# Start-up rebalanced between the sync and GpSimd queues: the load of the second input tile, and the order of the table split and the channel index generation

A Trainium2 kernel in raw Bass, reviewed for correctness before it was run.

## The reference

~~~python
import numpy as np
import jax
import jax.numpy as jnp
def _softmax(x, axis=-1):
    return jax.nn.softmax(x, axis=axis)
def _gelu(x):
    return jax.nn.gelu(x, approximate=True)
def _silu(x):
    return jax.nn.silu(x)
def _sigmoid(x):
    return jax.nn.sigmoid(x)
def _layernorm(x, axis=-1, eps=1e-05):
    m = jnp.mean(x, axis=axis, keepdims=True)
    v = jnp.var(x, axis=axis, keepdims=True)
    return (x - m) / jnp.sqrt(v + eps)
def _scatter_add(tgt, idx, src, axis=0):
    return tgt.at[idx].add(src)
def _segment_sum(src, seg, n):
    return jax.ops.segment_sum(src, seg, n)
kernel_name = 'mk_adaln_ffn_d1_seqx_r8_4db4c5'
def setup_inputs(seed: int=0):
    np.random.seed(seed)
    _w = jnp.asarray
    def _rec_inputs():
        import jax
        import jax.numpy as jnp
        _rk = jax.random.key(seed)
        x = -7.109e-05 + 0.9999 * jax.random.normal(jax.random.fold_in(_rk, 1), (64, 32, 512), jnp.float32)
        _lenS = 32 - jax.random.randint(jax.random.fold_in(_rk, 7), (64,), 0, max(1, 32 // 4) + 1, jnp.int32)
        _lenS2 = 32 - jax.random.randint(jax.random.fold_in(_rk, 8), (64,), 0, max(1, 32 // 4) + 1, jnp.int32)
        itok_B_0_15 = jax.random.randint(jax.random.fold_in(_rk, 11), (64,), 0, 16, jnp.int32)
        return (x, itok_B_0_15)
    x, itok_B_0_15 = _rec_inputs()
    def _L0_cond_setup():
        import jax, jax.numpy as jnp
        import numpy as np
        B, C, T = (64, 32, 512)
        S, D = (16, 32)
        key = jax.random.key(seed)
        k1, k2, k3 = jax.random.split(key, 3)
        x = jax.random.normal(k1, (B, C, T), dtype=jnp.float32)
        condition = jax.random.randint(k2, (B,), 0, S, dtype=jnp.int64)
        bound = float(np.sqrt(6.0 / C))
        weights = jax.random.uniform(k3, (S, C, D), dtype=jnp.float32, minval=-bound, maxval=bound)
        return {'x': x, 'condition': condition, 'weights': weights}
    _L0_cond_all = _L0_cond_setup()
    _L0_cond_in = {k: v for k, v in _L0_cond_all.items() if k in ('weights',)}
    del _L0_cond_all
    def _L0_ffn_setup():
        import jax, jax.numpy as jnp
        import numpy as np
        BATCH, TOK, DIM, OUT = (4, 256, 512, 512)
        E, R, TOP_K = (8, 16, 2)
        SCALING = 16.0 / R
        key = jax.random.key(seed)
        ks = jax.random.split(key, 6)
        return {'x': jax.random.normal(ks[0], (BATCH, TOK, DIM), dtype=jnp.float32), 'W_base': jax.random.normal(ks[1], (OUT, DIM), dtype=jnp.float32) / np.sqrt(DIM), 'b_base': jax.random.normal(ks[2], (OUT,), dtype=jnp.float32) * 0.01, 'W_gate': jax.random.normal(ks[3], (E, DIM), dtype=jnp.float32) * 0.01, 'A': jax.random.normal(ks[4], (E, R, DIM), dtype=jnp.float32) / np.sqrt(DIM), 'B': jax.random.normal(ks[5], (OUT, OUT // OUT * R * 0 + R), dtype=jnp.float32)[None].repeat(E, 0) * 0.0 + jax.random.normal(ks[5], (E, OUT, R), dtype=jnp.float32) * 0.02}
    _L0_ffn_all = _L0_ffn_setup()
    _L0_ffn_in = {k: v for k, v in _L0_ffn_all.items() if k in ('W_base', 'b_base', 'W_gate', 'A', 'B')}
    del _L0_ffn_all
    return {'x': x, 'itok_B_0_15': itok_B_0_15, 'L0_cond_weights': _L0_cond_in['weights'], 'L0_ffn_W_base': _L0_ffn_in['W_base'], 'L0_ffn_b_base': _L0_ffn_in['b_base'], 'L0_ffn_W_gate': _L0_ffn_in['W_gate'], 'L0_ffn_A': _L0_ffn_in['A'], 'L0_ffn_B': _L0_ffn_in['B']}
def reference(x, itok_B_0_15, L0_cond_weights, L0_ffn_W_base, L0_ffn_b_base, L0_ffn_W_gate, L0_ffn_A, L0_ffn_B):
    import jax
    import jax.numpy as jnp
    def _L0_cond_ref(x, condition, weights):
        import jax, jax.numpy as jnp
        import numpy as np
        B, C, T = (64, 32, 512)
        S, D = (16, 32)
        W = weights[condition]
        return jnp.einsum('bct,bcd->bdt', x, W)
    def _L0_ffn_ref(x, W_base, b_base, W_gate, A, B):
        import jax, jax.numpy as jnp
        import numpy as np
        BATCH, TOK, DIM, OUT = (4, 256, 512, 512)
        E, R, TOP_K = (8, 16, 2)
        SCALING = 16.0 / R
        result = jnp.einsum('bnd,od->bno', x, W_base) + b_base
        logits = jnp.einsum('bnd,ed->bne', x, W_gate)
        probs = jax.nn.softmax(logits.astype(jnp.float32), axis=-1)
        top_p, top_i = jax.lax.top_k(probs, TOP_K)
        top_p = top_p / jnp.sum(top_p, axis=-1, keepdims=True)
        top_p = top_p.astype(x.dtype)
        route_w = jnp.sum(jax.nn.one_hot(top_i, E, dtype=x.dtype) * top_p[..., None], axis=-2)
        h = jnp.einsum('bnd,erd->bner', x, A)
        hw = h * route_w[..., None]
        delta = jnp.einsum('bner,eor->bno', hw, B)
        return result + delta * SCALING
    x = x + _L0_ffn_ref(_L0_cond_ref(x, itok_B_0_15, L0_cond_weights), L0_ffn_W_base, L0_ffn_b_base, L0_ffn_W_gate, L0_ffn_A, L0_ffn_B)
    return x
_drawn_inputs = setup_inputs
def setup_inputs(seed=0):
    import zlib
    import numpy as np
    out = dict(_drawn_inputs(seed))
    spreads = {}
    factors = {'L0_ffn_b_base': 8.0}
    for name, (base, spread) in spreads.items():
        noise = np.random.default_rng([zlib.crc32(name.encode()), seed]).standard_normal(out[name].shape)
        drawn = base * np.exp(spread * noise) if base else spread * noise
        out[name] = jnp.asarray(drawn.astype(out[name].dtype))
    for name, factor in factors.items():
        out[name] = (out[name] * factor).astype(out[name].dtype)
    return out
~~~

## The kernel before

This version passed the check below.

~~~python
import concourse.bass as bass
from concourse import mybir
from contextlib import ExitStack
def adaln_ffn_kernel(
    nc: bass.Bass,
    x: bass.AP,
    cond: bass.AP,
    cond_w: bass.AP,
    w_all: bass.AP,
    b_lora: bass.AP,
    bias: bass.AP,
    out: bass.AP,
):
    f32 = mybir.dt.float32
    f32r = mybir.dt.float32r
    bf16 = mybir.dt.bfloat16
    i32 = mybir.dt.int32
    u32 = mybir.dt.uint32
    ALU = mybir.AluOpType
    ACT = mybir.ActivationFunctionType
    AXIS = mybir.AxisListType
    P = 128
    BATCHES, C, D = x.shape
    Q = P // C
    TILES = BATCHES // Q
    CHUNKS = D // P
    RANKS = b_lora.shape[0]
    E = w_all.shape[1] - D - RANKS
    R = RANKS // E
    OUT = D
    ROWS = cond_w.shape[0]
    K = ROWS // P
    BASE, H, G = OUT // 2, RANKS // 2, E // 2
    HALF = BASE + H
    ALL = 2 * HALF + E
    SIDE = H + BASE + H + E
    LAST = TILES - 1
    ORDER = [(c, n) for c in range(CHUNKS) for n in range(3)]
    FIRST_ORDER = [(0, 0), (0, 1), (0, 2), (1, 0), (1, 2), (2, 0), (1, 1), (2, 2), (2, 1), (3, 0), (3, 2), (3, 1)]
    SHARED_CHUNK = 1
    STEPS = len(ORDER)
    TURN_AT, LORA_AT = 4, 9
    SECOND_MIX_AT = 4
    TAIL = LAST - 1, LAST
    STEPS_BETWEEN = 8
    TAIL_TURN_AT = 6, 9, 6
    PICKED = 2
    PICK_READY = {(0, 0): 1, (0, K // 2): 2, (1, 0): 3}
    WARM_BEFORE, WARM_BEHIND, WARM_BETWEEN, WARM_AFTER = (512, 512, 512, 256), (512, 512), (128,), ((512,), (128,))
    x_tiles = x.rearrange("(t q) c n -> t (q c) n", q=Q)
    out_tiles = out.rearrange("(t q) c n -> t (q c) n", q=Q)
    batch_cond = cond.rearrange("(q c) t -> c q t", c=C)[0, :, :]
    w_chunks = w_all.rearrange("(c p) n -> c p n", p=P)
    ctx = ExitStack()
    with ctx:
        def sb(name, shape, dt=f32):
            return ctx.enter_context(nc.sbuf_tensor(name, shape, dt))
        def ps(name):
            return ctx.enter_context(nc.psum_tensor(name, [P, 512], f32))
        def sem(name):
            return ctx.enter_context(nc.semaphore(name))
        x_sb = sb("x_sb", [P, TILES, D])
        w_raw = sb("w_raw", [P, CHUNKS, ALL])
        w_hi = sb("w_hi", [P, CHUNKS, ALL], f32r)
        w_lo = sb("w_lo", [P, CHUNKS, ALL], f32r)
        b_raw = sb("b_raw", [P, OUT])
        b_hi = sb("b_hi", [P, OUT], f32r)
        b_lo = sb("b_lo", [P, OUT], f32r)
        bias_sb = sb("bias_sb", [P, OUT])
        ones = nc.const_aps.tensor(1.0, [P, 512], bf16)
        ident = sb("ident", [P, P])
        diag_mask = sb("diag_mask", [P, Q, C])
        channel = sb("channel", [P, 1], i32)
        expert_ids = sb("expert_ids", [P, E])
        first_cond = sb("first_cond", [Q, TILES], i32)
        own_row = sb("own_row", [Q, Q])
        own_cond = sb("own_cond", [Q, PICKED, Q], bf16)
        PARTS = 3
        table = sb("table", [P, PARTS, K, C])
        table_parts = table.ap().bitcast(bf16).rearrange("p s k (d h) -> p s k d h", h=2)[:, :, :, :, 1]
        row_less_channel = sb("row_less_channel", [P, K, C])
        pick = sb("pick", [P, PICKED, K, Q, C], bf16)
        cond_sb = sb("cond_sb", [P, TILES], i32)
        row_ids = sb("row_ids", [P, TILES], i32)
        mixw = sb("mixw", [P, TILES, C])
        mix = [sb(f"mix{i}", [P, Q, C]) for i in range(2)]
        y_hi = [sb(f"y_hi{i}", [P, D], f32r) for i in range(2)]
        y_lo = [sb(f"y_lo{i}", [P, D], f32r) for i in range(2)]
        hw = [sb(f"hw{i}", [P, RANKS]) for i in range(2)]
        hwT_hi = [sb(f"hwT_hi{i}", [P, P], f32r) for i in range(2)]
        hwT_lo = [sb(f"hwT_lo{i}", [P, P], f32r) for i in range(2)]
        top = sb("top", [P, 8])
        top_ids = sb("top_ids", [P, 8], u32)
        one_hot = sb("one_hot", [P, 2, E])
        second = sb("second", [P, 1])
        total = sb("total", [P, 1])
        weight = sb("weight", [P, 1])
        route = sb("route", [P, E])
        y_ps = [ps(f"y_ps{i}") for i in range(2)]
        main_ps = [ctx.enter_context(nc.psum_tensor(f"main_ps{i}", [P, 2, 512], f32)) for i in range(2)]
        hwT_ps = [ps(f"hwT_ps{i}") for i in range(2)]
        cond_ps = main_ps[1][:, 1, 0:PICKED * Q].rearrange("p (t q) -> p t q", t=PICKED)
        picked_ps = [main_ps[t][:, 0, 0:PARTS * C].rearrange("p (s d) -> p s d", s=PARTS) for t in range(PICKED)]
        x_landed = [sem(f"x_landed{t}") for t in range(TILES)]
        mixw_landed = [sem(f"mixw_landed{t}") for t in range(PICKED, TILES)]
        first_cond_landed = sem("first_cond_landed")
        cond_landed = sem("cond_landed")
        table_landed = sem("table_landed")
        w_landed = [sem(f"w_landed{c}") for c in range(CHUNKS)]
        b_landed = sem("b_landed")
        bias_landed = sem("bias_landed")
        own_row_ready = sem("own_row_ready")
        row_less_channel_ready = sem("row_less_channel_ready")
        table_part_ready = sem("table_part_ready")
        channel_ready = sem("channel_ready")
        cleared = sem("cleared")
        mask_cleared = sem("mask_cleared")
        mask_ready = sem("mask_ready")
        experts_ready = sem("experts_ready")
        ident_ready = sem("ident_ready")
        own_cond_ready = sem("own_cond_ready")
        cond_spread = sem("cond_spread")
        pick_ready = sem("pick_ready")
        picked = sem("picked")
        first_mixw_ready = sem("first_mixw_ready")
        rows_ready = sem("rows_ready")
        mix_ready = sem("mix_ready")
        xb_ready = sem("xb_ready")
        w_hi_ready = sem("w_hi_ready")
        w_rest_ready = sem("w_rest_ready")
        w_lo_ready = sem("w_lo_ready")
        b_hi_ready = sem("b_hi_ready")
        b_lo_ready = sem("b_lo_ready")
        first_y_done = sem("first_y_done")
        first_y_hi_ready = sem("first_y_hi_ready")
        first_y_lo_ready = sem("first_y_lo_ready")
        y_done = sem("y_done")
        y_hi_ready = sem("y_hi_ready")
        y_lo_ready = sem("y_lo_ready")
        main_done = sem("main_done")
        top_ready = sem("top_ready")
        ids_ready = sem("ids_ready")
        one_hot_ready = sem("one_hot_ready")
        second_ready = sem("second_ready")
        total_ready = sem("total_ready")
        weight_ready = sem("weight_ready")
        hw_ready = sem("hw_ready")
        hwT_done = sem("hwT_done")
        hwT_hi_ready = sem("hwT_hi_ready")
        hwT_lo_ready = sem("hwT_lo_ready")
        base_done = sem("base_done")
        result_ready = sem("result_ready")
        stored = sem("stored")
        def side_sums(t):
            return main_ps[t % 2][:, 1, 0:SIDE]
        def base_sums(t):
            return [main_ps[t % 2][:, 0, 0:BASE], main_ps[t % 2][:, 1, H:H + BASE]]
        def two_runs(of, step, count):
            first = of[:, 0:count]
            return bass.AP(first.tensor, first.offset, [first.ap[0], [step, 2], [1, count]])
        def first_halves():
            for h, bank in enumerate((y_ps[0], hwT_ps[0])):
                f = slice(h * D // 2, (h + 1) * D // 2)
                yield bank[:, 0:D // 2], y_hi[0][:, f], y_lo[0][:, f]
        block = ctx.enter_context(nc.Block())
        @block.sync
        def _(sp):
            def load_x(t):
                sp.dma_start(x_sb[:, t, :], x_tiles[t, :, :]).then_inc(x_landed[t], 16)
            def load_w(c):
                sp.dma_start(w_raw[:, c, :], w_chunks[c, :, :]).then_inc(w_landed[c], 16)
            sp.dma_start(first_cond[:, :], batch_cond).then_inc(first_cond_landed, 16)
            load_x(0)
            load_w(0)
            load_x(1)
            load_w(1)
            load_w(2)
            load_w(3)
            sp.dma_start(b_raw[:, :], b_lora).then_inc(b_landed, 16)
            load_x(2)
            sp.wait_ge(mixw_landed[0], 16)
            sp.dma_start(bias_sb[:, :], bias.to_broadcast([P, OUT])).then_inc(bias_landed, 16)
            load_x(3)
            for t in range(LAST):
                if t + 4 < TILES:
                    sp.wait_ge(y_done, t + 2)
                    load_x(t + 4)
                sp.wait_ge(result_ready, t + 1)
                sp.dma_start(out_tiles[t, :, :], x_sb[:, t, :]).then_inc(stored, 16)
            sp.wait_ge(result_ready, TILES + 1)
            sp.dma_start(out_tiles[LAST, :, 0:BASE], x_sb[:, LAST, 0:BASE]).then_inc(stored, 16)
            sp.wait_ge(stored, 16 * (TILES + 1))
        @block.gpsimd
        def _(pool):
            pool.memset(own_row[:, :], 0.0).then_inc(cleared, 1)
            pool.wait_ge(cleared, 1)
            pool.affine_select(out=own_row[:, :], in_=own_row[:, :], compare_op=ALU.not_equal,
                               fill=float(C), base=0, pattern=[[-1, Q]], channel_multiplier=1)\
                .then_inc(own_row_ready, 1)
            pool.iota(row_less_channel[:, :, :], [[1, K], [-1, C]], base=0, channel_multiplier=K,
                      allow_small_or_imprecise_dtypes=True).then_inc(row_less_channel_ready, 1)
            pool.wait_ge(own_row_ready, 1)
            pool.wait_ge(row_less_channel_ready, 1)
            for q in range(Q):
                last = pool.iota(channel[q * C:(q + 1) * C, :], [[0, 1]], base=0, channel_multiplier=1)
            last.then_inc(channel_ready, 1)
            pool.wait_ge(channel_ready, 1)
            pool.wait_ge(table_part_ready, 1)
            pool.tensor_tensor(table[:, 2, :, :], table[:, 1, :, :], table_parts[:, 1, :, :],
                               ALU.subtract).then_inc(table_part_ready, 1)
            def gather(t):
                pool.indirect_dma_start(mixw[:, t, :], None, cond_w,
                                        bass.IndirectOffsetOnAxis(row_ids[:, t:t + 1], 0))\
                    .then_inc(mixw_landed[t - PICKED], 16)
            pool.wait_ge(rows_ready, 1)
            gather(2)
            gather(3)
            pool.memset(ident[:, :], 0.0).then_inc(cleared, 1)
            pool.wait_ge(cleared, 2)
            pool.affine_select(out=ident[:, :], in_=ident[:, :], compare_op=ALU.not_equal, fill=1.0,
                               base=0, pattern=[[-1, P]], channel_multiplier=1).then_inc(ident_ready, 1)
            pool.iota(expert_ids[:, :], [[1, E]], base=0, channel_multiplier=0,
                      allow_small_or_imprecise_dtypes=True).then_inc(experts_ready, 1)
            for t in range(4, TILES):
                pool.wait_ge(y_done, t - 2)
                gather(t)
        @block.scalar
        def _(act):
            def split_w(c):
                act.wait_ge(w_landed[c], 16)
                n = slice(0, HALF if c == SHARED_CHUNK else ALL)
                act.activation(w_hi[:, c, n], w_raw[:, c, n], ACT.Copy).then_inc(w_hi_ready, 1)
            def split_y(t):
                act.wait_ge(y_done, t + 1)
                if t >= 2:
                    act.wait_ge(main_done, t - 1)
                act.activation(y_hi[t % 2][:, :], y_ps[t % 2][:, :], ACT.Copy).then_inc(y_hi_ready, 1)
            def exp_second(t):
                act.wait_ge(top_ready, t + 1)
                act.activation(second[:, :], top[:, 0:1], ACT.Exp, bias=top[:, 1:2], scale=-1.0)\
                    .then_inc(second_ready, 1)
            def split_hwT(t):
                act.wait_ge(hwT_done, t + 1)
                if t >= 2:
                    act.wait_ge(base_done, t - 1)
                act.activation(hwT_hi[t % 2][:, :], hwT_ps[t % 2][:, 0:P], ACT.Copy)\
                    .then_inc(hwT_hi_ready, 1)
            act.dma_start(table[:, 0, :, :], cond_w.rearrange("(p k) d -> p k d", k=K)).then_inc(table_landed, 16)
            act.dma_start(cond_sb[:, :], cond).then_inc(cond_landed, 16)
            split_w(0)
            for (y, hi, _), done, ready in zip(first_halves(), (first_y_done, y_done),
                                               (first_y_hi_ready, y_hi_ready)):
                act.wait_ge(done, 1)
                act.activation(hi, y, ACT.Copy).then_inc(ready, 1)
            split_w(1)
            split_w(2)
            split_w(3)
            split_y(1)
            act.wait_ge(b_landed, 16)
            act.activation(b_hi[:, :], b_raw[:, :], ACT.Copy).then_inc(b_hi_ready, 1)
            for t in range(1, TILES):
                exp_second(t - 1)
                if t < LAST:
                    split_y(t + 1)
                split_hwT(t - 1)
            exp_second(LAST)
            split_hwT(LAST)
            act.wait_ge(result_ready, TILES)
            act.dma_start(out_tiles[LAST, :, BASE:OUT], x_sb[:, LAST, BASE:OUT]).then_inc(stored, 16)
        @block.vector
        def _(dve):
            dve.memset(diag_mask[:, :, :], 0.0).then_inc(mask_cleared, 1)
            dve.wait_ge(mask_cleared, 1)
            for q in range(Q):
                last = dve.memset(diag_mask[q * C:(q + 1) * C, q, :], 1.0)
            last.then_inc(mask_ready, 1)
            dve.wait_ge(first_cond_landed, 16)
            dve.wait_ge(own_row_ready, 1)
            dve.tensor_tensor(own_cond[:, :, :], own_row[:, :].unsqueeze(1).to_broadcast([Q, PICKED, Q]),
                              first_cond[:, 0:PICKED].unsqueeze(2).to_broadcast([Q, PICKED, Q]),
                              ALU.mult).then_inc(own_cond_ready, 1)
            dve.wait_ge(table_landed, 16)
            dve.tensor_tensor(table[:, 1, :, :], table[:, 0, :, :], table_parts[:, 0, :, :],
                              ALU.subtract).then_inc(table_part_ready, 1)
            dve.wait_ge(row_less_channel_ready, 1)
            dve.wait_ge(cond_spread, 1)
            def compare(t, rows):
                shape = [P, rows.stop - rows.start, Q, C]
                dve.tensor_tensor(pick[:, t, rows, :, :],
                                  cond_ps[:, t, :].unsqueeze(1).unsqueeze(3).to_broadcast(shape),
                                  row_less_channel[:, rows, :].unsqueeze(2).to_broadcast(shape),
                                  ALU.is_equal).then_inc(pick_ready, 1)
            compare(0, slice(0, K // 2))
            compare(0, slice(K // 2, K))
            compare(1, slice(0, K))
            def select(t):
                if t < PICKED:
                    dve.wait_ge(picked, t + 1)
                    dve.tensor_reduce(mixw[:, t, :], picked_ps[t].rearrange("p s d -> p d s"), AXIS.X, ALU.add)\
                        .then_inc(first_mixw_ready, 1)
                    dve.wait_ge(first_mixw_ready, t + 1)
                    dve.wait_ge(mask_ready, 1)
                else:
                    dve.wait_ge(mixw_landed[t - PICKED], 16)
                if t >= 2:
                    dve.wait_ge(y_done, t - 1)
                dve.tensor_tensor(mix[t % 2][:, :, :],
                                  mixw[:, t, :].unsqueeze(1).to_broadcast([P, Q, C]),
                                  diag_mask[:, :, :], ALU.mult).then_inc(mix_ready, 1)
            def low_w(c):
                dve.wait_ge(w_hi_ready, c + 1)
                dve.tensor_tensor(w_lo[:, c, :], w_raw[:, c, :], w_hi[:, c, :].bitcast(f32),
                                  ALU.subtract).then_inc(w_lo_ready, 1)
            def high_w_rest():
                dve.wait_ge(w_landed[SHARED_CHUNK], 16)
                dve.tensor_copy(w_hi[:, SHARED_CHUNK, HALF:ALL], w_raw[:, SHARED_CHUNK, HALF:ALL])\
                    .then_inc(w_rest_ready, 1)
                dve.wait_ge(w_rest_ready, 1)
            def low_b():
                dve.wait_ge(b_hi_ready, 1)
                dve.tensor_tensor(b_lo[:, :], b_raw[:, :], b_hi[:, :].bitcast(f32), ALU.subtract)\
                    .then_inc(b_lo_ready, 1)
            def low_y(t):
                dve.wait_ge(y_hi_ready, t + 1)
                dve.tensor_tensor(y_lo[t % 2][:, :], y_ps[t % 2][:, :], y_hi[t % 2][:, :].bitcast(f32),
                                  ALU.subtract).then_inc(y_lo_ready, 1)
            def route_tile(t, h, logits):
                dve.wait_ge(main_done, t + 1)
                if t >= 1:
                    dve.wait_ge(second_ready, t)
                dve.max(top[:, :], logits).then_inc(top_ready, 1)
                dve.wait_ge(top_ready, t + 1)
                dve.max_index(top_ids[:, :], top[:, :], logits).then_inc(ids_ready, 1)
                dve.wait_ge(ids_ready, t + 1)
                dve.tensor_tensor(one_hot[:, :, :],
                                  expert_ids[:, :].unsqueeze(1).to_broadcast([P, 2, E]),
                                  top_ids[:, 0:2].unsqueeze(2).to_broadcast([P, 2, E]),
                                  ALU.is_equal).then_inc(one_hot_ready, 1)
                dve.wait_ge(second_ready, t + 1)
                dve.tensor_scalar(total[:, :], second[:, :], 1.0, None, ALU.add).then_inc(total_ready, 1)
                dve.wait_ge(one_hot_ready, t + 1)
                if t >= 1:
                    dve.wait_ge(hw_ready, t)
                dve.scalar_tensor_tensor(out=route[:, :], in0=one_hot[:, 1, :], scalar=second[:, 0:1],
                                         in1=one_hot[:, 0, :], op0=ALU.mult, op1=ALU.add)
                dve.wait_ge(total_ready, t + 1)
                dve.reciprocal(weight[:, :], total[:, :]).then_inc(weight_ready, 1)
                dve.wait_ge(weight_ready, t + 1)
                dve.scalar_tensor_tensor(
                    out=hw[t % 2][:, :].rearrange("p (h e r) -> p h e r", h=2, e=G),
                    in0=h.rearrange("p h (e r) -> p h e r", e=G),
                    scalar=weight[:, 0:1],
                    in1=route[:, :].rearrange("p (h e) -> p h e", h=2).unsqueeze(3).to_broadcast([P, 2, G, R]),
                    op0=ALU.mult, op1=ALU.mult).then_inc(hw_ready, 1)
            def low_hwT(t):
                dve.wait_ge(hwT_hi_ready, t + 1)
                dve.tensor_tensor(hwT_lo[t % 2][:, :], hwT_ps[t % 2][:, 0:P], hwT_hi[t % 2][:, :].bitcast(f32),
                                  ALU.subtract).then_inc(hwT_lo_ready, 1)
            def add_bias(t):
                if t == 0:
                    dve.wait_ge(bias_landed, 16)
                dve.wait_ge(y_done, t + 1)
                dve.tensor_tensor(x_sb[:, t, :], x_sb[:, t, :], bias_sb[:, :], ALU.add).then_inc(xb_ready, 1)
            def finish(t, sums):
                tile = x_sb[:, t, :].rearrange("p (h n) -> p h n", h=2)
                dve.tensor_tensor(tile, sums, tile, ALU.add).then_inc(result_ready, 1)
            select(0)
            dve.wait_ge(cond_landed, 16)
            dve.wait_ge(channel_ready, 1)
            dve.scalar_tensor_tensor(out=row_ids[:, :], in0=cond_sb[:, :], scalar=float(C),
                                     in1=channel[:, 0:1].to_broadcast([P, TILES]),
                                     op0=ALU.mult, op1=ALU.add).then_inc(rows_ready, 1)
            select(1)
            low_w(0)
            for (y, hi, lo), have, ready in zip(first_halves(), (first_y_hi_ready, y_hi_ready),
                                                (first_y_lo_ready, y_lo_ready)):
                dve.wait_ge(have, 1)
                dve.tensor_tensor(lo, y, hi.bitcast(f32), ALU.subtract).then_inc(ready, 1)
            high_w_rest()
            low_w(1)
            low_w(2)
            low_w(3)
            low_y(1)
            select(2)
            dve.wait_ge(experts_ready, 1)
            def route_tail(t):
                side = side_sums(t)
                route_tile(t, two_runs(side, H + BASE, H), side[:, SIDE - E:SIDE])
            for t in range(1, LAST):
                before = main_ps[(t - 1) % 2]
                route_tile(t - 1, before[:, :, BASE:HALF], before[:, 1, HALF:HALF + E])
                if t == 1:
                    low_b()
                if t + 2 < TILES:
                    select(t + 2)
                if t < LAST - 1:
                    low_hwT(t - 1)
                    low_y(t + 1)
                else:
                    low_y(t + 1)
                    low_hwT(t - 1)
                if t < LAST - 2:
                    add_bias(t - 1)
                if t == LAST - 3:
                    add_bias(LAST - 3)
                if t == LAST - 2:
                    add_bias(LAST - 2)
                    add_bias(LAST - 1)
                if t == LAST - 1:
                    add_bias(LAST)
                dve.wait_ge(base_done, t)
                dve.wait_ge(xb_ready, t)
                finish(t - 1, before[:, :, 0:BASE])
            route_tail(LAST - 1)
            low_hwT(LAST - 1)
            route_tail(LAST)
            dve.wait_ge(base_done, LAST)
            dve.wait_ge(xb_ready, TILES)
            finish(LAST - 1, two_runs(main_ps[(LAST - 1) % 2].ap().rearrange("p h n -> p (h n)"), 512 + H, BASE))
            low_hwT(LAST)
            for i, half in enumerate((1, 0)):
                n = slice(half * BASE, (half + 1) * BASE)
                dve.wait_ge(base_done, LAST + i + 1)
                dve.tensor_tensor(x_sb[:, LAST, n], base_sums(LAST)[half], x_sb[:, LAST, n],
                                  ALU.add).then_inc(result_ready, 1)
        @block.tensor
        def _(pe):
            def warm_up(columns):
                for n in columns:
                    pe.matmul(hwT_ps[1][:, 0:n], ones[:, 0:P], ones[:, 0:n], start=True, stop=True)
            def mix_tile(t):
                pe.wait_ge(mix_ready, t + 1)
                pe.wait_ge(x_landed[t], 16)
                if t >= 2:
                    pe.wait_ge(y_lo_ready, t - 1)
                for c in range(CHUNKS):
                    f = slice(c * P, (c + 1) * P)
                    dst = y_ps[t % 2][:, f]
                    if t == 0 and c >= CHUNKS // 2:
                        dst = hwT_ps[0][:, (c - CHUNKS // 2) * P:(c - CHUNKS // 2 + 1) * P]
                    last = pe.matmul(dst, x_sb[:, t, f], mix[t % 2][:, :, :], start=True, stop=True)
                    if t == 0 and c == CHUNKS // 2 - 1:
                        last.then_inc(first_y_done, 1)
                last.then_inc(y_done, 1)
            def operands(c, n, t):
                y, w = ((y_hi, w_hi), (y_hi, w_lo), (y_lo, w_hi))[n]
                return y[t % 2][:, c * P:(c + 1) * P], w[:, c, :]
            def main_step(t, i, c, n):
                y, w = operands(c, n, t)
                for half in range(2):
                    n_cols = HALF + half * E
                    last = pe.matmul(main_ps[t % 2][:, half, 0:n_cols], y,
                                     w[:, half * HALF:half * HALF + n_cols],
                                     start=i == 0, stop=i == STEPS - 1)
                if i == STEPS - 1:
                    last.then_inc(main_done, 1)
            def turn(t):
                pe.wait_ge(hw_ready, t + 1)
                if t >= 2:
                    pe.wait_ge(hwT_lo_ready, t - 1)
                pe.transpose(hwT_ps[t % 2][:, 0:P], hw[t % 2][:, :], ident[:, :]).then_inc(hwT_done, 1)
            def lora(t, sums):
                pe.wait_ge(hwT_lo_ready, t + 1)
                for n, (h, w) in enumerate(((hwT_hi, b_hi), (hwT_hi, b_lo), (hwT_lo, b_hi))):
                    for half in range(2):
                        last = pe.matmul(sums[half], h[t % 2][:, :],
                                         w[:, half * BASE:(half + 1) * BASE],
                                         start=False, stop=n == 2, skip_group_check=True)
                last.then_inc(base_done, 1)
            warm_up(WARM_BEFORE)
            pe.wait_ge(own_cond_ready, 1)
            pe.matmul(cond_ps, ones[0:Q, 0:P], own_cond[:, :, :], start=True, stop=True).then_inc(cond_spread, 1)
            warm_up(WARM_BEHIND)
            pe.wait_ge(table_part_ready, PARTS - 1)
            for t in range(PICKED):
                for k in range(K):
                    if (t, k) in PICK_READY:
                        pe.wait_ge(pick_ready, PICK_READY[t, k])
                    last = pe.matmul(picked_ps[t], pick[:, t, k, :, :], table_parts[:, :, k, :],
                                     start=k == 0, stop=k == K - 1)
                    if (t, k) == (0, K // 2 - 1):
                        warm_up(WARM_BETWEEN)
                last.then_inc(picked, 1)
                warm_up(WARM_AFTER[t])
            mix_tile(0)
            mix_tile(1)
            for i, (c, n) in enumerate(FIRST_ORDER):
                if n == 0:
                    pe.wait_ge(w_hi_ready, c + 1)
                    if c == SHARED_CHUNK:
                        pe.wait_ge(w_rest_ready, 1)
                if n == 1:
                    pe.wait_ge(w_lo_ready, c + 1)
                if i == 0:
                    pe.wait_ge(first_y_hi_ready, 1)
                if (c, n) == (0, 2):
                    pe.wait_ge(first_y_lo_ready, 1)
                if (c, n) == (CHUNKS // 2, 0):
                    pe.wait_ge(y_lo_ready, 1)
                main_step(0, i, c, n)
            pe.wait_ge(ident_ready, 1)
            for t in range(1, LAST - 1):
                if t > 1:
                    mix_tile(t + 1)
                if t == 1:
                    pe.wait_ge(y_hi_ready, 2)
                else:
                    pe.wait_ge(y_lo_ready, t + 1)
                    pe.wait_ge(result_ready, t - 1)
                for i, (c, n) in enumerate(ORDER):
                    if t == 1 and (c, n) == (0, 2):
                        pe.wait_ge(y_lo_ready, 2)
                    if i == SECOND_MIX_AT and t == 1:
                        mix_tile(2)
                    if i == TURN_AT:
                        turn(t - 1)
                    if i == LORA_AT:
                        if t == 1:
                            pe.wait_ge(b_lo_ready, 1)
                        lora(t - 1, [main_ps[(t - 1) % 2][:, half, 0:BASE] for half in range(2)])
                    main_step(t, i, c, n)
            def side_step(t, i):
                y, w = operands(*ORDER[i], t)
                last = pe.matmul(side_sums(t), y, w[:, BASE:ALL], start=i == 0, stop=i == STEPS - 1)
                if i == STEPS - 1:
                    last.then_inc(main_done, 1)
            def base_step(t, i):
                y, w = operands(*ORDER[i], t)
                pe.matmul(base_sums(t)[0], y, w[:, 0:BASE], start=i == 0, stop=i == STEPS - 1)
            one, two = TAIL
            mix_tile(two)
            pe.wait_ge(y_lo_ready, one + 1)
            pe.wait_ge(result_ready, one - 1)
            for i in range(STEPS):
                if i == TAIL_TURN_AT[0]:
                    turn(one - 1)
                side_step(one, i)
            lora(one - 1, [main_ps[(one - 1) % 2][:, half, 0:BASE] for half in range(2)])
            for i in range(STEPS_BETWEEN):
                base_step(one, i)
            pe.wait_ge(y_lo_ready, two + 1)
            pe.wait_ge(result_ready, two - 1)
            for i in range(STEPS):
                if i == TAIL_TURN_AT[1]:
                    turn(one)
                side_step(two, i)
            for i in range(STEPS_BETWEEN, STEPS):
                base_step(one, i)
            lora(one, base_sums(one))
            for i in range(STEPS):
                if i == TAIL_TURN_AT[2]:
                    turn(two)
                base_step(two, i)
            pe.wait_ge(hwT_hi_ready, TILES)
            for half in (1, 0):
                n = slice(half * BASE, (half + 1) * BASE)
                for k, (h, w) in enumerate(((hwT_hi, b_hi), (hwT_hi, b_lo), (hwT_lo, b_hi))):
                    if half == 1 and k == 2:
                        pe.wait_ge(hwT_lo_ready, TILES)
                    last = pe.matmul(base_sums(two)[half], h[two % 2][:, :], w[:, n], start=False, stop=k == 2,
                                     skip_group_check=True)
                last.then_inc(base_done, 1)
def kernel(**inputs):
    import numpy as np
    import concourse.bacc as bacc
    from concourse import mybir as mb
    from concourse.bass_utils import run_bass_kernel_spmd as run
    batches, channels, features = inputs["x"].shape
    quarter = 128 // channels
    ranks = inputs["L0_ffn_A"].shape[0] * inputs["L0_ffn_A"].shape[1]
    half_out, half_e = features // 2, inputs["L0_ffn_A"].shape[0] // 2
    base, gate = np.asarray(inputs["L0_ffn_W_base"]), np.asarray(inputs["L0_ffn_W_gate"])
    down, up = np.asarray(inputs["L0_ffn_A"]), np.asarray(inputs["L0_ffn_B"])
    columns = []
    for h in range(2):
        experts = slice(h * half_e, (h + 1) * half_e)
        columns += [base[h * half_out:(h + 1) * half_out], down[experts].reshape(-1, features)]
    arrays = {
        "x": inputs["x"],
        "cond": np.repeat(np.asarray(inputs["itok_B_0_15"]).reshape(-1, quarter).T, channels, axis=0),
        "cond_w": inputs["L0_cond_weights"].reshape(-1, channels),
        "w_all": np.concatenate(columns + [gate], axis=0).T,
        "b_lora": up.transpose(0, 2, 1).reshape(ranks, -1),
        "bias": inputs["L0_ffn_b_base"].reshape(1, -1),
    }
    arrays = {name: np.ascontiguousarray(a) for name, a in arrays.items()}
    nc = bacc.Bacc("TRN2", target_bir_lowering=False, num_devices=1)
    args = [nc.dram_tensor(name, a.shape, mb.dt.from_np(a.dtype), kind="ExternalInput").ap()
            for name, a in arrays.items()]
    out = nc.dram_tensor("out", (batches, channels, features), mb.dt.float32, kind="ExternalOutput").ap()
    adaln_ffn_kernel(nc, *args, out)
    r = run(nc, [arrays], core_ids=[0])
    return r.results[0]["out"]
~~~

## The change

The change shortens the path to the first matmuls. The sync queue no longer carries the load of x tile 1 ahead of the weight chunks. GpSimd issues that load itself, right after building `own_row`. GpSimd also computes the third bf16 part of the conditioning table before the `channel` iotas, because TensorE needs the table sooner than VectorE needs the row indices.

~~~diff
--- before.py
+++ after.py
@@ -171,9 +171,8 @@
                 sp.dma_start(w_raw[:, c, :], w_chunks[c, :, :]).then_inc(w_landed[c], 16)
             sp.dma_start(first_cond[:, :], batch_cond).then_inc(first_cond_landed, 16)
             load_x(0)
             load_w(0)
-            load_x(1)
             load_w(1)
             load_w(2)
             load_w(3)
             sp.dma_start(b_raw[:, :], b_lora).then_inc(b_landed, 16)
@@ -196,19 +195,21 @@
             pool.wait_ge(cleared, 1)
             pool.affine_select(out=own_row[:, :], in_=own_row[:, :], compare_op=ALU.not_equal,
                                fill=float(C), base=0, pattern=[[-1, Q]], channel_multiplier=1)\
                 .then_inc(own_row_ready, 1)
+            pool.dma_start(x_sb[:, 1, :], x_tiles[1, :, :]).then_inc(x_landed[1], 16)
             pool.iota(row_less_channel[:, :, :], [[1, K], [-1, C]], base=0, channel_multiplier=K,
                       allow_small_or_imprecise_dtypes=True).then_inc(row_less_channel_ready, 1)
             pool.wait_ge(own_row_ready, 1)
             pool.wait_ge(row_less_channel_ready, 1)
+            pool.wait_ge(table_part_ready, 1)
+            pool.tensor_tensor(table[:, 2, :, :], table[:, 1, :, :], table_parts[:, 1, :, :],
+                               ALU.subtract).then_inc(table_part_ready, 1)
+            pool.wait_ge(table_part_ready, PARTS - 1)
             for q in range(Q):
                 last = pool.iota(channel[q * C:(q + 1) * C, :], [[0, 1]], base=0, channel_multiplier=1)
             last.then_inc(channel_ready, 1)
             pool.wait_ge(channel_ready, 1)
-            pool.wait_ge(table_part_ready, 1)
-            pool.tensor_tensor(table[:, 2, :, :], table[:, 1, :, :], table_parts[:, 1, :, :],
-                               ALU.subtract).then_inc(table_part_ready, 1)
             def gather(t):
                 pool.indirect_dma_start(mixw[:, t, :], None, cond_w,
                                         bass.IndirectOffsetOnAxis(row_ids[:, t:t + 1], 0))\
                     .then_inc(mixw_landed[t - PICKED], 16)
~~~

## The check

The check is the build for the chip, then a run in the instruction-level simulator with its race detector on. The run must end, and the outputs must be finite and agree with the reference within bounds. The ways it can end:

A. it passes
B. a data race: two accesses to the same memory (SBUF, PSUM or DRAM) that nothing orders, a PSUM bank conflict among them
C. a semaphore race: a wait that different increments can meet, or an increment or clear that is not ordered with a wait and can change what the wait sees
D. deadlock or hang: instructions wait on each other for ever, whether the build finds the cycle, the simulator stops, or the run times out
E. NaN or inf turns up in an output or on the way
F. wrong values: finite, but they differ from the reference by more than the check allows
G. a read of memory that was never written or still holds another tile's data, or an access out of bounds
H. the build refuses the kernel: no space, an operand or instruction that the hardware rules do not allow, or a check of the builder such as low-precision accumulation
I. the chip stops the program with an error

## The review, before the run

**The moved load (x tile 1).**
- `x_landed[1]` now receives its only increment from `pool.dma_start(x_sb[:, 1, :], x_tiles[1, :, :]).then_inc(x_landed[1], 16)`.
- With 16 tiles, sync still loads 0, 2 and 3, then `load_x(t + 4)` for t = 0..11, which is tiles 4..15. Each tile is loaded exactly once, and each semaphore goes from 0 to 16 once.
- Both sides are fp32 and [128, 512], so there is no cast. A plain copy from the GpSimd queue is legal (the Trainium skill, "DMA: Bandwidth & Descriptors").
- The first reader is TensorE in `mix_tile(1)`, behind `pe.wait_ge(x_landed[t], 16)`.
- VectorE's `add_bias(1)` overwrites the slice after `dve.wait_ge(y_done, t + 1)`. That is `y_done` >= 2, which TensorE raises only after `mix_tile(1)`.
- The store waits for `result_ready`. Nothing relied on the position of this load in the sync queue, since every sync load has its own semaphore.

**Table parts.**
- `table_part_ready` has two increments: VectorE's (to 1) and GpSimd's (to 2). GpSimd's subtract stands behind `pool.wait_ge(table_part_ready, 1)`, so the two are ordered.
- The new `pool.wait_ge(table_part_ready, PARTS - 1)` needs 2, which takes both increments. TensorE waits for the same 2.
- Parts 0 and 1 reach TensorE transitively: `table_landed` to VectorE, VectorE to GpSimd, GpSimd to TensorE. The subtract reads only `table[:, 1]` and its bf16 view, both written before value 1.

**Deadlock.** This is the place that deserves the least trust, because the `channel` iotas now stand behind a VectorE result.
- GpSimd waits for VectorE's first table subtract. Before that, VectorE waits for `mask_cleared` (its own), `first_cond_landed` and `table_landed` (loads with no GpSimd dependency), and `own_row_ready`, which GpSimd raises earlier.
- After the subtract, VectorE needs `row_less_channel_ready`. GpSimd issues that iota before it blocks on the table.
- VectorE's `channel_ready` wait comes after `select(0)`. `select(0)` needs `picked` >= 1, so TensorE needs `table_part_ready` >= 2 and `pick_ready` up to 2. None of these needs `channel`. There is no cycle.
- Then `rows_ready` releases `gather(2)`, and `mixw_landed[0]` releases sync's bias load. All other weights and x tile 2 are issued before that sync wait.
- TensorE blocking at `mix_tile(1)` for a late x tile 1 is harmless. The load is issued before any GpSimd wait that needs VectorE.

**Channel and row indices.** The four iotas still fill partitions 0–127. The last increments `channel_ready`, and VectorE waits for it before `row_ids`. GpSimd reads `row_ids` only after `rows_ready`. The order against the table subtract does not matter, as the buffers are disjoint.

**Cross-core hazard on GpSimd.** Consecutive GpSimd instructions are not a barrier between its cores (the Trainium skill, "GPSIMD Engine Reference"). The `own_row` affine_select is behind `cleared`. The subtract works within each partition and waits on VectorE's semaphore. The DMA reads nothing GpSimd wrote.

**PSUM banks.** No PSUM access changed.
- `cond_ps` sits in `main_ps[1]` bank 1; the picked sums sit in bank 0 of each `main_ps`. So VectorE's compares and reductions do not share a bank with TensorE's concurrent writes.
- The first y halves are read by ScalarE, then by VectorE behind `first_y_hi_ready` and `y_hi_ready`.
- These are semaphore orderings, so later arrival of x tile 1 cannot open a window.

**Space, numerics, uninitialised reads.** There are no new buffers or semaphores. The arithmetic is identical. The software descriptor path was already used by the gathers, and 128 rows of 2 KiB is a modest transfer. VectorE may delay descriptor writing through the shared port, which costs time only.

Chances: A 94%, B 1.5%, C 1%, D 1.5%, E 0.2%, F 0.4%, G 0.4%, H 0.8%, I 0.2%.

Forecast: A

## The result

The version passed the check. It also gave the right result on a Trainium2 chip.

## An earlier try

An earlier version of this change failed with a data race:

~~~text
RaceCondition: Serialization hazard (Pool instruction with Q7 core 2 writing SBUF partitions 32-47 then Pool instruction with Q7 core 0 writing SBUF partitions 32-47): the earlier instruction is Pool instruction #10 and engine Pool is only synchronized with Pool instructions through #9 when the current instruction issues; two Q7 cores both reading, or both writing, the same 16 SBUF partitions at the same time can corrupt data and hang the Pool engine (seen on trn2 hardware). Make the Pool engine wait for the earlier instruction's completion before it issues the current one.
Earlier instruction:
I-132 :  PL TensorTensor wait:S[table_part_ready]>=1 out=[dt.float32@table_set+256:[[384, 128], [1, 128]]] in=[dt.float32@table_set+128:[[384, 128], [1, 128]], dt.bfloat16@table_set+257:[[768, 128], [2, 128]]] op=AluOpType.subtract  update:S[table_part_ready]++1
Current instruction:
I-134 :  PL Iota out=[dt.int32@channel_set+32:[[1, 32], [1, 1]]] pattern=[[0, 1]] base=0 channel_multiplier=1 
~~~

From that version to this one:

~~~diff
--- before.py
+++ after.py
@@ -204,11 +204,11 @@
             pool.wait_ge(table_part_ready, 1)
             pool.tensor_tensor(table[:, 2, :, :], table[:, 1, :, :], table_parts[:, 1, :, :],
                                ALU.subtract).then_inc(table_part_ready, 1)
+            pool.wait_ge(table_part_ready, PARTS - 1)
             for q in range(Q):
                 last = pool.iota(channel[q * C:(q + 1) * C, :], [[0, 1]], base=0, channel_multiplier=1)
             last.then_inc(channel_ready, 1)
             pool.wait_ge(channel_ready, 1)
-            pool.wait_ge(table_part_ready, 2)
             def gather(t):
                 pool.indirect_dma_start(mixw[:, t, :], None, cond_w,
                                         bass.IndirectOffsetOnAxis(row_ids[:, t:t + 1], 0))\
~~~

## Which parts matter

Each of these was run through the same check:

- the change without its part at lines 200 to 200 (from `pool.iota(row_less_channel[:, :, :], [[1, K], [-1, C]], base=0, channe`) of the kernel before: deadlocked ("DeadlockException: Deadlock detected! / simulate(): machine quiescent with 25 timeline(s) still parked — deadlock: /   core 0 I-153: parked on SemWait { wait: SyncWait { sync_type: semaphore, id: 164, ant_name: Some("y_done"), wait_mode: sem_ge_imm, wait_value: Some(2), wait_reg: None }, receive_overhead_ns: 8 }")
- the change without its part at lines 204 to 204 (from `for q in range(Q):`) of the kernel before: deadlocked ("DeadlockException: Deadlock detected! / simulate(): machine quiescent with 14 timeline(s) still parked — deadlock: /   core 0 I-138: parked on SemWait { wait: SyncWait { sync_type: semaphore, id: 153, ant_name: Some("rows_ready"), wait_mode: sem_ge_imm, wait_value: Some(1), wait_reg: None }, receive_overhead_ns: 8 }")
- the change without its part at lines 208 to 210 (from `pool.wait_ge(table_part_ready, 1)`) of the kernel before: failed with a data race ("RaceCondition: Single-core race (core 0) / WRITE(table) without proper synchronization with prior op READ(table) which is PE instruction #8, but this WRITE is only synchronized with PE instructions through #0. / Prior Instruction I-845 :  PE Matmult wait:S[pick_ready]>=1 out=[dt.float32@main_ps0_set:[[1024, 128], [1, 96]]] in=[dt.bfloat16@table_set+1:[[768, 128], [256, 3], [2, 32]], dt.bfloat16@pick_set:[[1024, 128], [1, 128]]] start_tensor_calc=True stop_tensor_calc=False tile_size=(128, 128) tile_position=(0, 0) ")

## Why

**Subtract against the channel iotas.** This is the riskiest place, and the earlier try decides it. The subtract covers 128 partitions starting at 0. The iotas write `channel[q * C:(q + 1) * C, :]` with C = 32, so for q = 1 to 3 they start at partitions 32, 64 and 96.

The tool reports partitions 32-47 written by "Q7 core 2" for the subtract and by "Q7 core 0" for the iota at `channel_set+32`. Since `channel` holds one element per partition, that iota is q = 1. The bytes are disjoint (`table` and `channel`), but two cores could write the same 16 partitions at once. The message also suggests why q = 0 was not flagged: there the start partitions agree.

The earlier try had only `pool.wait_ge(table_part_ready, 1)` before the subtract and placed the wait for 2 after the iotas. The passing version has `pool.wait_ge(table_part_ready, PARTS - 1)` between the two. PARTS is 3, so the value is 2. VectorE's subtract gives 1 and GpSimd's gives 2, and GpSimd's own starts only at 1. Reaching 2 therefore means that the GpSimd subtract has completed. A wait for 1 there would already be met by VectorE alone and would leave the state of the earlier try (that exact edit was not run).

**On the other side of the iotas** stands `pool.wait_ge(channel_ready, 1)`, before the gathers and the 128-partition `ident` memset. In the kernel before, the same wait kept the iotas apart from the subtract that followed them.

**One subtract only.** Keeping the old copy as well (the run without lines 208 to 210) gives a second write of `table[:, 2]`. By then `table_part_ready` is already 2, so TensorE may be past `pe.wait_ge(table_part_ready, PARTS - 1)` and reading. The run failed with a race between WRITE(table) and TensorE's READ(table).

**No subtract at all** (the run without line 204).
- TensorE's wait for 2 stands before the picked matmuls, and the only remaining increment of `table_part_ready` is VectorE's.
- VectorE's wait for `picked` in `select(0)` stands before the row index computation.
- GpSimd's `pool.wait_ge(rows_ready, 1)` stands after the iotas.

So TensorE waits for an increment that no instruction gives, VectorE waits for TensorE, and GpSimd waits for VectorE. I-138, parked on `rows_ready`, is GpSimd, because no other engine waits on that semaphore.

**The moved load.** `x_landed[1]` gets its 16 only from the new `pool.dma_start(x_sb[:, 1, :], x_tiles[1, :, :])`. Without it (the run without line 200), TensorE finishes `mix_tile(0)`, which brings `y_done` to 1, and stops in `mix_tile(1)` at `pe.wait_ge(x_landed[t], 16)` with no increment left in the code. Several engines wait for `y_done` >= 2, and one of them is the parked wait that was printed. In the full version the load stands before every GpSimd wait that depends on VectorE, so it cannot be held up by the reordered subtract.

**No cycle from the new order.** VectorE reaches its table subtract needing only loads, its own mask clear and `own_row_ready`. The `row_less_channel` iota, which the compares need, is issued before GpSimd waits for VectorE. TensorE can then finish the picked sums without `channel`.

**Not settled.** No timing is shown, so whether the start-up became shorter is open. A version that keeps sync's `load_x(1)` beside the new load was not run. How cores are assigned to an instruction that starts at partition 32 is known here only from the tool message.

## On a chip

This version also gave the right result on a Trainium2 chip. The Trainium skill's "GPSIMD Engine Reference" says that consecutive GpSimd instructions are no barrier between its cores, so the real overlap depends on timing. The safety therefore rests on the wait in the code, not on one clean run.

## The review in hindsight

The forecast was right. What decided it was the tracing of the new GpSimd order against VectorE and TensorE without finding a cycle, and the counts: one load of each x tile, and value 2 of `table_part_ready` needing both increments.

One step was wrong: "The order against the table subtract does not matter, as the buffers are disjoint." The earlier try raced on exactly that order, with disjoint buffers. It was assumed that only shared bytes can conflict, while the tool flags two cores writing the same 16 partitions. The paragraph on the cross-core hazard looked at the affine_select, the subtract and the DMA, but skipped the iotas.

So the review counted the new wait correctly but never said what it protects, and its reasoning would also have cleared the earlier try. The code gave a cue: the iotas start at 32, 64 and 96 while the subtract starts at 0. The kernel before also had a completion wait on each side of the iotas, `row_less_channel_ready` in front and `channel_ready` behind.

## What to carry to other kernels

When GpSimd instructions are reordered, compare start partitions as well as buffers, against every earlier GpSimd instruction that has not been waited for and not just the one directly in front (here the q = 0 iota stood between the flagged pair). The tool shows that an instruction starting at partition 32 can put another core on partitions that an earlier full-height instruction is still writing, and it reports a race even where the bytes are disjoint. Put a wait that covers the earlier instruction's completion, or an explicit drain, between them; the wait's value must be one that cannot be reached without that instruction's own increment or, as with the `channel` iotas and `channel_ready` here, that of a later GpSimd compute instruction. When an instruction moves, check that exactly one copy remains: here a missing load or subtract deadlocked, and a doubled subtract raced.
